# A change to a kernel

A Trainium2 kernel in raw Bass. Each change is traced through the code before it is run; then its result is given, and at the end why.

## The inputs

The reference program's inputs, by name, type and shape:

~~~text
x: float32 [4, 1024, 256]
ctx_1024: float32 [4, 77, 256]
mask_BxS_ff1: float32 [4, 1024]
mask_BxS2_ik0: int32 [4, 77]
L0_xattn_Ws: float32 [256, 256]
L0_xattn_W: float32 [256, 256]
L0_xattn_w: float32 [256, 1]
L0_xattn_b: float32 [1, 256]
L0_xattn_Wcw: float32 [1, 256]
L0_xattn_bcw: float32 [1]
L0_xattn_Wcb: float32 [1, 256]
L0_xattn_bcb: float32 [1]
L0_ffn_gate: float32 [256, 8]
L0_ffn_W1: float32 [8, 256, 1024]
L0_ffn_b1: float32 [8, 1024]
L0_ffn_W2: float32 [8, 1024, 256]
L0_ffn_b2: float32 [8, 256]
L0_ffn_Ws1: float32 [256, 1024]
L0_ffn_bs1: float32 [1024]
L0_ffn_Ws2: float32 [1024, 256]
L0_ffn_bs2: float32 [256]
~~~

## The kernel

This version passes the check below. Parts that the changes do not touch are left out, as marked.

~~~python
from contextlib import ExitStack
import concourse.bass as bass
from concourse import mybir
F32 = mybir.dt.float32
F32R = mybir.dt.float32r
BF16 = mybir.dt.bfloat16
I32 = mybir.dt.int32
U32 = mybir.dt.uint32
ALU = mybir.AluOpType
ACT = mybir.ActivationFunctionType
AX = mybir.AxisListType
P = 128
BANK = 512
EPS = 1e-5
NEG = 1e30
PAD = -3.0e38
CAP_FACTOR = 1.0
MIN_CAP = 8
RSQRT_MAGIC = 1597463007.0
FIRST_BIT = 29
BASE, TOP = 16512, 229344
EARLY_PAIR, LATE_SPLIT = 8, 8
FIRST_DIRECT = (4, 3, 3, 3, 2, 2, 2, 2)
AHEAD = 3
LAG = 2
LIST_FILL = (2, 3)
SPLIT_TERMS = ((1, 0), (0, 1), (0, 0))
ROUTE_PLACES = FIRST_BIT + 1 + 4
def tanh_blocks(B, UPB, C, T, G):
    rows = -(-T // G)
    blocks = []
    def block(units, k):
        pieces = [(r, G * k + r, c) for r in range(G) if G * k + r < T for c in range(C)]
        if len(units) == 1 or len(pieces) <= G:
            blocks.append((units, k, pieces))
        else:
            for c in range(C):
                blocks.append((units, k, [p for p in pieces if p[2] == c]))
# ... lines 39 to 53 left out
def direct_pieces(n, units, pieces):
    if n < len(FIRST_DIRECT):
        return FIRST_DIRECT[n]
    if len(units) > 1:
        return 1 if n % 3 == 0 and len(pieces) > 2 else 0
    return 1
def work_order(blocks, B, UPB, C, M, J, E, XB, NH):
    UNITS = B * UPB
    LAST = len(blocks)
    va, vb = UNITS - 2, UNITS - 1
    passes = len(SPLIT_TERMS) * C
    order, slots = [], {}
    starts = [min(n for n in range(LAST) if UPB * bb in blocks[n][0]) for bb in range(B)]
    ends_at = {v: max(n for n in range(LAST) if v in blocks[n][0]) for v in range(UNITS)}
    def at_slots(base, places, stages):
        for place, steps in zip(places, stages, strict=True):
            slots.setdefault(base + place, []).extend(steps)
    def pre(v):
        return [[("x_stats", v)], [("x_guess", v), ("x_newton", v)], [("x_norm", v)], [("x_turn", v, c) for c in range(C)],
                [("x_turned", v, c) for c in range(C)], *[[("project", v, co)] for co in range(C)],
                *[[("feat", v, co)] for co in range(C)]]
    def tail(v):
        return [[("rho_out", v)], [("rho_turn", v)], [("att_shift", v)], [("att_exp", v)], [("weigh", v, 0)],
                [("weigh", v, 1), ("gate_in", v)], [("gates", v)], [("y_guess", v), ("y_newton", v)],
                [("y_norm", v), ("store_xn2", v)], [("y_turn", v, c) for c in range(C)],
                *[[("y_turned", v, c)] for c in range(C)], [("whole", v)], [("logits", v)],
                [("logits_out", v), ("logits_turn", v)], [("logits_shift", v)]]
    def probs_of(v):
        return [[("logits_exp", v)], [("router", v)]]
    def down_ends(v):
        steps = [("down_end", v, half) for half in range(2)]
        steps.append(("store_out", v))
        if v + XB < UNITS:
            steps.append(("load_x", v + XB))
        return steps
# ... lines 89 to 106 left out
        before = starts[bb - 1]
# ... lines 108 to 119 left out
        begin, step = (starts[bb] + 15, 2.0) if bb + 1 < B else (starts[bb] + 14, 1.6)
# ... lines 121 to 126 left out
    def add(n):
        order.append(("add", n))
# ... lines 129 to 140 left out
    def fill(n=1):
        for _ in range(n):
            if filler:
                order.extend(filler.pop(0))
    def late_ffn(v):
        steps = []
        for m in range(M + 1):
            if m < M:
                steps.append([("up", v, m, 0, passes), ("gelu", v, m)])
            if m > 0:
                steps += [[("down", v, m - 1, 0, J // 2)], [("down", v, m - 1, J // 2, J)]]
        steps.append(down_ends(v))
        return steps
    filler += late_ffn(va) + late_ffn(vb)
    def split(ex):
        return [step for name in ("w1", "w2") for step in (("split_hi", name, ex), ("split_lo", name, ex))]
    end = tail(vb)
    end[7] = [("y_guess", vb), ("y_newton_last", vb)]
    order += [*end[0], *end[1], *end[2], ("att_exp", vb), ("logits_exp", va), *end[4], *end[5], *end[6], ("router", va), *end[7]]
# ... lines 160 to 165 left out
    order += [("exp_again",), *end[12], *end[14], *end[15], ("logits_exp", vb)]
    fill(1)
    order += [("router", vb)]
    order += [("values",), ("load_expert", 0), *split(0), ("load_expert", 1)]
    for hf in range(NH):
        order += [("probs_turn", hf), ("probs_out", hf)]
    for bit in range(FIRST_BIT, -1, -1):
# ... lines 173 to 185 left out
    for ex in range(2):
        order.append(("mark", ex))
        fill(LIST_FILL[ex])
        for q in range(4):
            order += [("mark_slots", ex, q), ("list", ex, q)]
        order += [("listed", ex), ("fold", ex), ("folded", ex), ("gather", ex)]
    order.append(("load_b2",))
    def turn_gathered(ex):
        return [step for c in range(C) for step in (("g_turn", ex, c), ("g_hi", ex, c), ("g_lo", ex, c))]
    def up(ex, m):
        return [("e_up", ex, m), ("e_gelu", ex, m), ("e_hi", ex, m), ("e_lo", ex, m)]
    fill(len(filler))
    order += turn_gathered(0)
    for m in range(LAG):
        order += up(0, m)
    order += split(1)
    for ex in range(E):
        for m in range(M):
            ahead = m + LAG
            if ahead < M:
                order += up(ex, ahead)
            elif ex + 1 < E:
                order += up(ex + 1, ahead - M)
            order.append(("e_down", ex, m))
            if m == 0 and ex + 2 < E:
                order += [("load_expert", ex + 2), ("mark", ex + 2)]
            if m < 4 and ex + 2 < E:
                order.append(("mark_slots", ex + 2, m))
            if m == 2 and ex + 1 < E:
                order += turn_gathered(ex + 1)
            if m == 4 and ex + 2 < E:
                order += [("list", ex + 2, q) for q in range(4)] + [("listed", ex + 2)]
            if m == 5 and ex + 2 < E:
                order += [("fold", ex + 2), ("folded", ex + 2), ("gather", ex + 2)]
        order += [("e_out", ex), ("scatter", ex)]
        if ex + 2 < E:
            order += split(ex + 2)
    return order
def xattn_moe_kernel(nc, x, ctx_rows, ctx_mask, Ws, W, w, b, Wcw, bcw, Wcb, bcb,
                     gate, W1, b1, W2, b2, Ws1, bs1, Ws2, bs2, out, xn2_dram):
    B, S, D = x.shape
    T = ctx_rows.shape[1]
    E, _, H = W1.shape
    C = D // P
    M = H // P
    TOK = BANK
    J = TOK // P
    UPB = S // TOK
    UNITS = B * UPB
    NTOK = B * S
    NT = NTOK // P
    CAP = max(MIN_CAP, int(CAP_FACTOR * NTOK / E))
    A = CAP // P
    G = 4
    I = -(-T // G)
    R = G * I
    ZB, XB, UR = 4, 6, 4
    WIDTH = UPB * TOK
    JT = P // E
    NH = NT // JT
    HC = 4
    NL = 3
    assert D % P == 0 and CAP == TOK and I <= 32 and NT % JT == 0 and NH == 2 and UNITS % 2 == 0 and P % E == 0
    with ExitStack() as ctx:
        cursor = [BASE]
        def sb(name, shape, dt=F32, at=None):
            n = 1
            for k in shape[1:]:
                n *= k
            where = cursor[0] if at is None else at
            if at is None:
                cursor[0] += -(-n * (2 if dt == BF16 else 4) // 32) * 32
            return nc.alloc_sbuf_tensor_at(name, shape, dt, offset=where)
# ... lines 259 to 267 left out
        ones = sb("ones", [P, P])
# ... lines 269 to 271 left out
        fold = sb("fold", [P, 32])
# ... lines 273 to 277 left out
        NV = M * E + M + 4 * C
# ... lines 279 to 287 left out
        scale = sb("scale", [P, 2, J])
# ... lines 289 to 305 left out
        score = sb("score", [P, NL, A])
# ... lines 307 to 324 left out
        x_at = cursor[0]
# ... lines 326 to 329 left out
        w1_s = [sb("w1_s0", [P, 2, C, H], F32R)]
        w2_s = [sb("w2_s0", [P, 2, M, D], F32R)]
        w1_raw = sb("w1_raw", [P, C, H])
        w2_raw = sb("w2_raw", [P, M, D])
        V = 5
# ... lines 335 to 343 left out
        hid = sb("hid", [P, HC, TOK])
        hid_s = sb("hid_s", [P, HC, 2, TOK], F32R)
        y = sb("y", [P, 2, A, D])
        assert cursor[0] <= early_end, (cursor[0], early_end)
        xg_s = sb("xg_s", [P, 2, 2, C, TOK], F32R, at=tr_at)
        w1_s.append(sb("w1_s1", [P, 2, C, H], F32R, at=ws1_at))
        w2_s.append(sb("w2_s1", [P, 2, M, D], F32R, at=ws1_at + 2 * C * H * 4))
        unit_bytes = J * D * 4
        assert ws1_at + 2 * (C * H + M * D) * 4 <= x_at + 2 * unit_bytes
        assert [v % XB for v in (UNITS - 2, UNITS - 1)] == [0, 1]
        xg = sb("xg", [P, 2, A, D], at=x_at + 2 * unit_bytes)
        b2_rep = sb("b2_rep", [P, E, D], at=x_at + 4 * unit_bytes)
        ctx_sb = setup[0:T, 0:B * D].rearrange("p (b d) -> p b d", b=B)
        txt_t = setup[:, B * D:B * D + C * B * T].rearrange("p (c n) -> p c n", c=C)
        wide = setup[:, 2048:2048 + 2 * C * P].rearrange("p (v c m) -> p v c m", v=2, c=C)
# ... lines 359 to 362 left out
        banks = [ctx.enter_context(nc.psum_tensor(f"bank{i}", [P, BANK], F32)) for i in range(8)]
        RHO, UP, DOWN, MISC = (0, 1), (2, 3), (4, 5), (6, 7)
        va, vb = UNITS - 2, UNITS - 1
        LIST, SLOTS = MISC
        TOTAL = RHO[0]
        tot_ps = banks[TOTAL]
        SUM = {0: (4, 5), 1: (0, 1)}
        out_rows = out.rearrange("b s d -> (b s) d")
        passes = len(SPLIT_TERMS) * C
        blocks = tanh_blocks(B, UPB, C, T, G)
        LAST = len(blocks)
        batch_end = [max(n for n in range(LAST) if blocks[n][0][0] // UPB == bb) for bb in range(B)]
        unit_end = [max(n for n in range(LAST) if v in blocks[n][0]) for v in range(UNITS)]
        order = work_order(blocks, B, UPB, C, M, J, E, XB, NH)
        EMPTIES = {
            "vec_out": lambda: UP[0], "txt_t": lambda c: DOWN[c], "txt_bias": lambda co: UP[co],
            "wide_out": lambda i: DOWN[i], "x_turned": lambda v, c: MISC[c], "feat": lambda v, co: MISC[co],
# ... lines 380 to 382 left out
            "left": lambda: TOTAL, "ranked": lambda name: TOTAL, "slots": lambda: MISC[0], "listed": lambda ex: LIST,
            "folded": lambda ex: SLOTS, "g_lo": lambda ex, c: MISC[c], "e_gelu": lambda ex, m: UP[m % 2],
        }
        BY_DMA = ("load_x", "load_expert", "load_b2", "store_xn2", "store_out", "gather", "scatter")
        count, at = {}, {}
        for step in order:
            kind, args = step[0], step[1:]
# ... lines 390 to 396 left out
        done_sem = {name: ctx.enter_context(nc.semaphore(name)) for name in count}
        final = {step[:3]: step for step in order if step[0] in ("up", "down")}
        def done(*step):
            name, n = at[step]
            return done_sem[name], n
        def signal(*step):
            return done_sem[at[step][0]]
        def semaphore(name):
            return ctx.enter_context(nc.semaphore(name))
        bank_empty = [done_sem[f"bank{i}_empty"] for i in range(8)]
        loaded = {name: semaphore(f"ld_{name}") for name in
# ... lines 408 to 410 left out
        xn2_stored = [semaphore(f"xn2_stored{v}") for v in range(UNITS)]
        stored = [semaphore(f"stored{v}") for v in range(UNITS)]
        gathered = [semaphore(f"gathered{k}") for k in range(2)]
        scattered = semaphore("scattered")
        consts = semaphore("consts")
        CONSTS = 11
        vector_link, pool_link = semaphore("vector_link"), semaphore("pool_link")
# ... lines 418 to 428 left out
        def x_rows(v):
            return x[v // UPB, (v % UPB) * TOK:(v % UPB + 1) * TOK, :].rearrange("(j p) d -> p j d", p=P)
        def bias_of(units, t, c):
            return txt_bias[:, c, units[0] // UPB * T + t:units[0] // UPB * T + t + 1]
        def feat_of(units, c):
            first = units[0] % UPB * TOK
            return feat[:, units[0] // UPB % 2, c, first:first + len(units) * TOK]
        block = ctx.enter_context(nc.Block())
        @block.sync
        def _(e):
            e.dma_start(x_ring[:, 0], x_rows(0)).then_inc(loaded["x0"], 16)
            e.dma_start(w_sb[:], W.rearrange("(c p) d -> p c d", p=P)).then_inc(loaded["w"], 16)
            e.dma_start(ctx_sb, ctx_rows.rearrange("b t d -> t b d")).then_inc(loaded["ctx"], 16)
            e.dma_start(ws_sb[:], Ws.rearrange("(c p) d -> p c d", p=P)).then_inc(loaded["ws"], 16)
            for name, src in vec_sources:
                e.dma_start(vec_rows[col[name]:col[name] + src.shape[0], :], src).then_inc(loaded[name], 16)
            e.dma_start(mask_i, ctx_mask.rearrange("b t -> (b t)").partition_broadcast(P)).then_inc(loaded["mask"], 16)
            e.dma_start(bc[:, 0:1], bcw.partition_broadcast(P)).then_inc(loaded["bcw"], 16)
            e.dma_start(bc[:, 1:2], bcb.partition_broadcast(P)).then_inc(loaded["bcb"], 16)
            e.dma_start(gate_sb[:], gate.rearrange("(c p) e -> p c e", p=P)).then_inc(loaded["gate"], 16)
            e.dma_start(bs2_rep[:], bs2.partition_broadcast(P)).then_inc(loaded["bs2"], 16)
            e.dma_start(x_ring[:, 1], x_rows(1)).then_inc(loaded["x1"], 16)
            e.dma_start(ws1_raw, Ws1.rearrange("(c p) h -> p c h", p=P)).then_inc(loaded["ws1"], 16)
            e.dma_start(ws2_sb[:], Ws2.rearrange("(m p) d -> p m d", p=P)).then_inc(loaded["ws2"], 16)
            for v in range(2, XB):
                e.dma_start(x_ring[:, v], x_rows(v)).then_inc(loaded[f"x{v}"], 16)
            for step in order:
                kind, args = step[0], step[1:]
                if kind == "store_xn2":
                    v, = args
                    e.wait_ge(*done("y_norm", v))
                    e.dma_start(xn2_dram[v * TOK:(v + 1) * TOK, :].rearrange("(j p) d -> p j d", p=P),
                                xn2[:, v % 2]).then_inc(xn2_stored[v], 16)
                elif kind == "store_out":
                    v, = args
                    rows = out[v // UPB, (v % UPB) * TOK:(v % UPB + 1) * TOK, :]
                    e.wait_ge(*done("down_end", v, 0))
                    e.wait_ge(*done("down_end", v, 1))
                    e.dma_start(rows.rearrange("(j p) d -> p j d", p=P), x_ring[:, v % XB]).then_inc(stored[v], 16)
                elif kind == "load_x":
                    v, = args
                    e.wait_ge(stored[v - XB], 16)
                    e.dma_start(x_ring[:, v % XB], x_rows(v)).then_inc(loaded[f"x{v}"], 16)
                elif kind == "load_expert":
                    ex, = args
                    if ex == 0:
                        e.wait_ge(*done("router", vb))
                        e.wait_ge(*done("tanh", LAST - 1))
                        e.wait_ge(*done("rho", LAST - 1))
                        e.wait_ge(*done("y_turned", vb, C - 1))
                        e.wait_ge(xn2_stored[vb], 16)
                    else:
                        e.wait_ge(*done("split_lo", "w1", ex - 1))
                    e.dma_start(w1_raw[:], W1[ex].rearrange("(c p) h -> p c h", p=P)).then_inc(loaded[f"w1_{ex}"], 16)
                    if ex > 0:
                        e.wait_ge(*done("split_lo", "w2", ex - 1))
                    e.dma_start(w2_raw[:], W2[ex].rearrange("(m p) d -> p m d", p=P)).then_inc(loaded[f"w2_{ex}"], 16)
                elif kind == "load_b2":
                    e.wait_ge(stored[4], 16)
                    e.wait_ge(stored[5], 16)
                    e.dma_start(b2_rep[:], b2.rearrange("e d -> (e d)").partition_broadcast(P)).then_inc(loaded["b2"], 16)
        @block.tensor
        def _(e):
            used = [0] * 8
            sums, begun = {}, set()
            left = {(v, r): sum(p[0] == r for units, _, pieces in blocks if v in units for p in pieces)
                    for v in range(UNITS) for r in range(G)}
            def take(bank):
                if used[bank]:
                    e.wait_ge(bank_empty[bank], used[bank])
                used[bank] += 1
                return banks[bank]
            def turn_four(dst, src, c):
                for j in range(J):
                    ins = e.transpose(dst[:, j * P:(j + 1) * P], src[:, j, c * P:(c + 1) * P], ident[:])
                return ins
            for step in order:
# ... lines 506 to 662 left out
                elif kind == "g_turn":
                    ex, c = args
                    e.wait_ge(gathered[ex % 2], 16 * A * (ex // 2 + 1))
                    turn_four(take(MISC[c]), xg[:, ex % 2], c).then_inc(signal(*step), 1)
                elif kind == "e_up":
                    ex, m = args
                    k = ex % 2
                    if m == 0:
                        e.wait_ge(*done("g_lo", ex, 0))
                        e.wait_ge(*done("g_lo", ex, C - 1))
                        e.wait_ge(*done("split_lo", "w1", ex))
                    dst = take(UP[m % 2])
                    for c in range(C):
                        for n, (i, j) in enumerate(SPLIT_TERMS):
                            ins = e.matmul(dst[:], w1_s[k][:, i, c, m * P:(m + 1) * P], xg_s[:, k, j, c, :],
                                           start=c == 0 and n == 0, stop=c == C - 1 and n == 2)
                    ins.then_inc(signal(*step), 1)
                elif kind == "e_down":
                    ex, m = args
                    k, h = ex % 2, m % HC
                    if m == 0:
                        e.wait_ge(*done("split_lo", "w2", ex))
                        sums = [take(bank) for bank in SUM[k]]
                    e.wait_ge(*done("e_lo", ex, m))
                    for a in range(A):
                        part = sums[a // 2][:, a % 2 * D:(a % 2 + 1) * D]
                        for n, (i, j) in enumerate(SPLIT_TERMS):
                            ins = e.matmul(part, hid_s[:, h, i, a * P:(a + 1) * P], w2_s[k][:, j, m, :],
                                           start=(m == 0 and n == 0 and a % 2 == 0), stop=(m == M - 1 and n == 2),
                                           skip_group_check=True)
                    ins.then_inc(signal(*step), 1)
        @block.scalar
        def _(e):
            for step in order:
# ... lines 697 to 740 left out
                    e.activation(u[:, m % UR], banks[UP[m % 2]][:], ACT.Gelu_apprx_tanh,
                                 bias=vec[:, col["bs1"] + m:col["bs1"] + m + 1]).then_inc(signal(*step), 1)
                elif kind == "split_hi":
                    name, ex = args
                    raw, parts = (w1_raw, w1_s[ex % 2]) if name == "w1" else (w2_raw, w2_s[ex % 2])
                    e.wait_ge(loaded[f"{name}_{ex}"], 16)
                    if ex == 1:
                        e.wait_ge(*done(*final["up", vb, M - 1]))
                        e.wait_ge(*done(*final["down", vb, M - 1]))
                        e.wait_ge(stored[va], 16)
                        e.wait_ge(stored[vb], 16)
                    elif ex > 1:
                        e.wait_ge(*done("e_down", ex - 2, M - 1))
                    e.activation(parts[:, 0], raw[:], ACT.Copy).then_inc(signal(*step), 1)
                elif kind == "g_hi":
                    ex, c = args
                    e.wait_ge(*done("g_turn", ex, c))
# ... lines 758 to 761 left out
                    else:
                        e.wait_ge(*done("e_up", ex - 2, M - 1))
                    e.activation(xg_s[:, ex % 2, 0, c, :], banks[MISC[c]][:], ACT.Copy).then_inc(signal(*step), 1)
                elif kind == "e_gelu":
                    ex, m = args
                    n, cb = ex * M + m, col["b1"] + ex * M + m
                    e.wait_ge(*done("e_up", ex, m))
                    if n >= HC:
                        e.wait_ge(*done("e_lo", (n - HC) // M, (n - HC) % M))
                    e.activation(hid[:, m % HC, :], banks[UP[m % 2]][:], ACT.Gelu_apprx_tanh,
                                 bias=vec[:, cb:cb + 1]).then_inc(signal(*step), 1)
                elif kind == "e_hi":
                    ex, m = args
                    n = ex * M + m
                    e.wait_ge(*done("e_gelu", ex, m))
                    if n >= HC:
                        e.wait_ge(*done("e_down", (n - HC) // M, (n - HC) % M))
                    e.activation(hid_s[:, m % HC, 0, :], hid[:, m % HC, :], ACT.Copy).then_inc(signal(*step), 1)
        @block.gpsimd
        def _(e):
            linked = 0
            def link(ins):
                nonlocal linked
                linked += 1
                ins.then_inc(pool_link, 1)
            e.memset(ident[:], 0.0).then_inc(consts, 1)
            e.wait_ge(consts, 1)
# ... lines 789 to 803 left out
            for step in order:
# ... lines 805 to 834 left out
                elif kind == "values":
# ... lines 836 to 844 left out
                    link(e.tensor_copy(vals[:, :, :, 2], probs[:]))
                    e.wait_ge(pool_link, linked)
                    link(e.tensor_tensor(rest[:], probs[:], vals[:, :, :, 2], ALU.subtract))
                    e.wait_ge(pool_link, linked)
                    link(e.tensor_copy(vals[:, :, :, 3], rest[:]))
                    e.wait_ge(pool_link, linked)
                    e.tensor_tensor(vals[:, :, :, 4], rest[:], vals[:, :, :, 3],
                                    ALU.subtract).then_inc(signal(*step), 1)
                elif kind == "split_lo":
                    name, ex = args
                    raw, parts = (w1_raw, w1_s[ex % 2]) if name == "w1" else (w2_raw, w2_s[ex % 2])
                    e.wait_ge(*done("split_hi", name, ex))
                    e.tensor_tensor(parts[:, 1], raw[:], parts[:, 0].bitcast(F32),
                                    ALU.subtract).then_inc(signal(*step), 1)
                elif kind == "gather":
                    ex, = args
                    e.wait_ge(*done("folded", ex))
                    if ex == 0:
                        e.wait_ge(stored[2], 16)
                        e.wait_ge(stored[3], 16)
                        for v in range(UNITS):
                            e.wait_ge(xn2_stored[v], 16)
                    elif ex > 1:
                        e.wait_ge(*done("g_turn", ex - 2, C - 1))
                    for a in range(A):
                        where = bass.IndirectOffsetOnAxis(idx[:, ex % NL, a:a + 1].bitcast(U32), 0)
                        e.indirect_dma_start(xg[:, ex % 2, a, :], None, xn2_dram[:, :], where).then_inc(gathered[ex % 2], 16)
                elif kind == "scatter":
                    ex, = args
                    if ex == 0:
                        for v in range(UNITS):
                            e.wait_ge(stored[v], 16)
                    else:
                        e.wait_ge(scattered, 16 * A * ex)
                    for a in range(A):
                        where = bass.IndirectOffsetOnAxis(idx[:, ex % NL, a:a + 1].bitcast(U32), 0)
                        e.wait_ge(done_sem["e_out"], A * ex + a + 1)
                        e.indirect_dma_start(out_rows, where, y[:, ex % 2, a, :], None,
                                             compute_op=ALU.add).then_inc(scattered, 16)
            e.wait_ge(scattered, 16 * A * E)
        @block.vector
        def _(e):
            linked = 0
            def link(ins):
                nonlocal linked
                linked += 1
                ins.then_inc(vector_link, 1)
            def normalise(src, dst, mean, factor):
                for j in range(J):
                    ins = e.tensor_scalar(dst[:, j, :], src[:, j, :], mean[:, j:j + 1], factor[:, j:j + 1], ALU.subtract, ALU.mult)
                return ins
            def rsqrt_guess(ry, ve):
                link(e.tensor_scalar(ry.bitcast(I32), ve.bitcast(I32), 1, None, ALU.logical_shift_right))
                e.wait_ge(vector_link, linked)
                return e.tensor_scalar(ry.bitcast(I32), ry.bitcast(I32), -1.0, RSQRT_MAGIC, ALU.mult, ALU.add)
            for step in order:
# ... lines 901 to 1277 left out
                elif kind == "g_lo":
# ... lines 1279 to 1281 left out
                    e.tensor_tensor(xg_s[:, ex % 2, 1, c, :], banks[MISC[c]][:], hi.bitcast(F32),
                                    ALU.subtract).then_inc(signal(*step), 1)
                elif kind == "e_lo":
                    ex, m = args
                    h = m % HC
                    e.wait_ge(*done("e_hi", ex, m))
                    e.tensor_tensor(hid_s[:, h, 1, :], hid[:, h, :], hid_s[:, h, 0, :].bitcast(F32),
                                    ALU.subtract).then_inc(signal(*step), 1)
                elif kind == "e_out":
                    ex, = args
                    k = ex % 2
                    e.wait_ge(*done("e_down", ex, M - 1))
                    if ex == 0:
                        e.wait_ge(loaded["b2"], 16)
                    elif ex > 1:
                        e.wait_ge(scattered, 16 * A * (ex - 1))
                    for a in range(A):
                        bank = SUM[k][a // 2]
                        ins = e.tensor_tensor(y[:, k, a, :], banks[bank][:, a % 2 * D:(a % 2 + 1) * D], b2_rep[:, ex, :], ALU.add)
                        if a % 2 == 1:
                            ins.then_inc(bank_empty[bank], 1)
                            e.wait_ge(bank_empty[bank], count[f"bank{bank}_empty"] + ex // 2 + 1)
                        else:
                            link(ins)
                            e.wait_ge(vector_link, linked)
                        e.tensor_scalar(y[:, k, a, :], y[:, k, a, :], score[:, ex % NL, a:a + 1], None,
                                        ALU.mult).then_inc(signal(*step), 1)
_INS = ['x', 'ctx_1024', 'mask_BxS2_ik0', 'L0_xattn_Ws', 'L0_xattn_W', 'L0_xattn_w', 'L0_xattn_b', 'L0_xattn_Wcw',
        'L0_xattn_bcw', 'L0_xattn_Wcb', 'L0_xattn_bcb', 'L0_ffn_gate', 'L0_ffn_W1', 'L0_ffn_b1', 'L0_ffn_W2',
        'L0_ffn_b2', 'L0_ffn_Ws1', 'L0_ffn_bs1', 'L0_ffn_Ws2', 'L0_ffn_bs2']
def kernel(**inputs):
# ... lines 1313 to 1317 left out
    arrays, args = {}, []
    for name in _INS:
        a = _np.ascontiguousarray(inputs[name])
        arrays[f"in_{name}_dram"] = a
        args.append(nc.dram_tensor(f"in_{name}_dram", a.shape, _mybir.dt.from_np(a.dtype), kind="ExternalInput").ap())
    shape = tuple(inputs['x'].shape)
    out = nc.dram_tensor("out_0_dram", shape, _mybir.dt.float32, kind="ExternalOutput").ap()
    xn2 = nc.dram_tensor("xn2_dram", (shape[0] * shape[1], shape[2]), _mybir.dt.float32, kind="Internal").ap()
# ... lines 1326 to 1329 left out
~~~

## The check

Each version is built for the chip and then run in the instruction-level simulator with its race detector on. The run must end, and the outputs must be finite and agree with the reference within bounds. A version can fail by a data race, a semaphore race, a deadlock, NaN or inf, wrong values, a read of memory that it has not written, or a refusal by the build. The simulator fills memory that was never written with NaN and refuses most reads of bytes that still belong to an earlier tile.

## Change 1, to the kernel above

~~~diff
--- before.py
+++ after.py
@@ -23,6 +23,7 @@
 FIRST_DIRECT = (4, 3, 3, 3, 2, 2, 2, 2)
 AHEAD = 3
 LAG = 2
+B2_ROWS = 33
 LIST_FILL = (2, 3)
 SPLIT_TERMS = ((1, 0), (0, 1), (0, 0))
 ROUTE_PLACES = FIRST_BIT + 1 + 4
@@ -57,7 +58,7 @@
     if len(units) > 1:
         return 1 if n % 3 == 0 and len(pieces) > 2 else 0
     return 1
-def work_order(blocks, B, UPB, C, M, J, E, XB, NH):
+def work_order(blocks, B, UPB, C, M, J, E, A, XB, NH):
     UNITS = B * UPB
     LAST = len(blocks)
     va, vb = UNITS - 2, UNITS - 1
@@ -152,8 +153,8 @@
         steps.append(down_ends(v))
         return steps
     filler += late_ffn(va) + late_ffn(vb)
-    def split(ex):
-        return [step for name in ("w1", "w2") for step in (("split_hi", name, ex), ("split_lo", name, ex))]
+    def split(name, ex, h):
+        return [("split_hi", name, ex, h), ("split_lo", name, ex, h)]
     end = tail(vb)
     end[7] = [("y_guess", vb), ("y_newton_last", vb)]
     order += [*end[0], *end[1], *end[2], ("att_exp", vb), ("logits_exp", va), *end[4], *end[5], *end[6], ("router", va), *end[7]]
@@ -166,7 +167,9 @@
     order += [("exp_again",), *end[12], *end[14], *end[15], ("logits_exp", vb)]
     fill(1)
     order += [("router", vb)]
-    order += [("values",), ("load_expert", 0), *split(0), ("load_expert", 1)]
+    order += [("values",), ("load_w1", 0), ("load_w2", 0)]
+    order += [step for name in ("w1", "w2") for h in range(2) for step in split(name, 0, h)]
+    order += [("load_w1", 1), ("load_w2", 1), ("b2_rows",), ("load_b2",), ("split_b2",)]
     for hf in range(NH):
         order += [("probs_turn", hf), ("probs_out", hf)]
     for bit in range(FIRST_BIT, -1, -1):
@@ -189,7 +192,6 @@
         for q in range(4):
             order += [("mark_slots", ex, q), ("list", ex, q)]
         order += [("listed", ex), ("fold", ex), ("folded", ex), ("gather", ex)]
-    order.append(("load_b2",))
     def turn_gathered(ex):
         return [step for c in range(C) for step in (("g_turn", ex, c), ("g_hi", ex, c), ("g_lo", ex, c))]
     def up(ex, m):
@@ -198,7 +200,6 @@
     order += turn_gathered(0)
     for m in range(LAG):
         order += up(0, m)
-    order += split(1)
     for ex in range(E):
         for m in range(M):
             ahead = m + LAG
@@ -206,20 +207,44 @@
                 order += up(ex, ahead)
             elif ex + 1 < E:
                 order += up(ex + 1, ahead - M)
-            order.append(("e_down", ex, m))
-            if m == 0 and ex + 2 < E:
-                order += [("load_expert", ex + 2), ("mark", ex + 2)]
-            if m < 4 and ex + 2 < E:
-                order.append(("mark_slots", ex + 2, m))
-            if m == 2 and ex + 1 < E:
-                order += turn_gathered(ex + 1)
-            if m == 4 and ex + 2 < E:
-                order += [("list", ex + 2, q) for q in range(4)] + [("listed", ex + 2)]
-            if m == 5 and ex + 2 < E:
-                order += [("fold", ex + 2), ("folded", ex + 2), ("gather", ex + 2)]
-        order += [("e_out", ex), ("scatter", ex)]
-        if ex + 2 < E:
-            order += split(ex + 2)
+            if m < M - 1:
+                order.append(("e_down", ex, m))
+            else:
+                order += [step for a in range(A) for step in (("e_sum", ex, a), ("e_out", ex, a))]
+                order.append(("scatter", ex))
+            after, next_but_one = ex + 1 < E, ex + 2 < E
+            if m == 0:
+                if after:
+                    order += split("w1", ex + 1, 0)
+                if next_but_one:
+                    order.append(("mark", ex + 2))
+            elif m == 1:
+                if after:
+                    order += split("w1", ex + 1, 1)
+                if next_but_one:
+                    order += [("load_w1", ex + 2), ("mark_slots", ex + 2, 0)]
+            elif m == 2:
+                if next_but_one:
+                    order.append(("mark_slots", ex + 2, 1))
+                if after:
+                    order += turn_gathered(ex + 1)
+            elif m == 3:
+                if next_but_one:
+                    order += [("mark_slots", ex + 2, 2), ("mark_slots", ex + 2, 3)]
+            elif m == 4:
+                if next_but_one:
+                    order += [("list", ex + 2, q) for q in range(4)]
+                if after:
+                    order += split("w2", ex + 1, 0)
+                if next_but_one:
+                    order.append(("listed", ex + 2))
+            elif m == 5:
+                if next_but_one:
+                    order.append(("fold", ex + 2))
+                if after:
+                    order += split("w2", ex + 1, 1)
+                if next_but_one:
+                    order += [("load_w2", ex + 2), ("folded", ex + 2), ("gather", ex + 2)]
     return order
 def xattn_moe_kernel(nc, x, ctx_rows, ctx_mask, Ws, W, w, b, Wcw, bcw, Wcb, bcb,
                      gate, W1, b1, W2, b2, Ws1, bs1, Ws2, bs2, out, xn2_dram):
@@ -344,6 +369,8 @@
         hid = sb("hid", [P, HC, TOK])
         hid_s = sb("hid_s", [P, HC, 2, TOK], F32R)
         y = sb("y", [P, 2, A, D])
+        b2_s = sb("b2_s", [B2_ROWS, E * D], F32R)
+        one_rows = sb("one_rows", [B2_ROWS, P], F32R)
         assert cursor[0] <= early_end, (cursor[0], early_end)
         xg_s = sb("xg_s", [P, 2, 2, C, TOK], F32R, at=tr_at)
         w1_s.append(sb("w1_s1", [P, 2, C, H], F32R, at=ws1_at))
@@ -352,7 +379,7 @@
         assert ws1_at + 2 * (C * H + M * D) * 4 <= x_at + 2 * unit_bytes
         assert [v % XB for v in (UNITS - 2, UNITS - 1)] == [0, 1]
         xg = sb("xg", [P, 2, A, D], at=x_at + 2 * unit_bytes)
-        b2_rep = sb("b2_rep", [P, E, D], at=x_at + 4 * unit_bytes)
+        b2_raw = sb("b2_raw", [B2_ROWS, E * D], at=x_at + 4 * unit_bytes)
         ctx_sb = setup[0:T, 0:B * D].rearrange("p (b d) -> p b d", b=B)
         txt_t = setup[:, B * D:B * D + C * B * T].rearrange("p (c n) -> p c n", c=C)
         wide = setup[:, 2048:2048 + 2 * C * P].rearrange("p (v c m) -> p v c m", v=2, c=C)
@@ -373,7 +400,7 @@
         LAST = len(blocks)
         batch_end = [max(n for n in range(LAST) if blocks[n][0][0] // UPB == bb) for bb in range(B)]
         unit_end = [max(n for n in range(LAST) if v in blocks[n][0]) for v in range(UNITS)]
-        order = work_order(blocks, B, UPB, C, M, J, E, XB, NH)
+        order = work_order(blocks, B, UPB, C, M, J, E, A, XB, NH)
         EMPTIES = {
             "vec_out": lambda: UP[0], "txt_t": lambda c: DOWN[c], "txt_bias": lambda co: UP[co],
             "wide_out": lambda i: DOWN[i], "x_turned": lambda v, c: MISC[c], "feat": lambda v, co: MISC[co],
@@ -383,7 +410,7 @@
             "left": lambda: TOTAL, "ranked": lambda name: TOTAL, "slots": lambda: MISC[0], "listed": lambda ex: LIST,
             "folded": lambda ex: SLOTS, "g_lo": lambda ex, c: MISC[c], "e_gelu": lambda ex, m: UP[m % 2],
         }
-        BY_DMA = ("load_x", "load_expert", "load_b2", "store_xn2", "store_out", "gather", "scatter")
+        BY_DMA = ("load_x", "load_w1", "load_w2", "load_b2", "store_xn2", "store_out", "gather", "scatter")
         count, at = {}, {}
         for step in order:
             kind, args = step[0], step[1:]
@@ -433,6 +460,12 @@
         def feat_of(units, c):
             first = units[0] % UPB * TOK
             return feat[:, units[0] // UPB % 2, c, first:first + len(units) * TOK]
+        def halves(name, ex, h):
+            raw, parts = (w1_raw, w1_s[ex % 2]) if name == "w1" else (w2_raw, w2_s[ex % 2])
+            n = raw.shape[1] // 2
+            return raw[:, h * n:(h + 1) * n], [parts[:, i, h * n:(h + 1) * n] for i in range(2)]
+        def down_of(ex, m):
+            return ("e_down", ex, m) if m < M - 1 else ("e_sum", ex, A - 1)
         block = ctx.enter_context(nc.Block())
         @block.sync
         def _(e):
@@ -469,7 +502,7 @@
                     v, = args
                     e.wait_ge(stored[v - XB], 16)
                     e.dma_start(x_ring[:, v % XB], x_rows(v)).then_inc(loaded[f"x{v}"], 16)
-                elif kind == "load_expert":
+                elif kind == "load_w1":
                     ex, = args
                     if ex == 0:
                         e.wait_ge(*done("router", vb))
@@ -478,15 +511,18 @@
                         e.wait_ge(*done("y_turned", vb, C - 1))
                         e.wait_ge(xn2_stored[vb], 16)
                     else:
-                        e.wait_ge(*done("split_lo", "w1", ex - 1))
+                        e.wait_ge(*done("split_lo", "w1", ex - 1, 1))
                     e.dma_start(w1_raw[:], W1[ex].rearrange("(c p) h -> p c h", p=P)).then_inc(loaded[f"w1_{ex}"], 16)
+                elif kind == "load_w2":
+                    ex, = args
                     if ex > 0:
-                        e.wait_ge(*done("split_lo", "w2", ex - 1))
+                        e.wait_ge(*done("split_lo", "w2", ex - 1, 1))
                     e.dma_start(w2_raw[:], W2[ex].rearrange("(m p) d -> p m d", p=P)).then_inc(loaded[f"w2_{ex}"], 16)
                 elif kind == "load_b2":
-                    e.wait_ge(stored[4], 16)
-                    e.wait_ge(stored[5], 16)
-                    e.dma_start(b2_rep[:], b2.rearrange("e d -> (e d)").partition_broadcast(P)).then_inc(loaded["b2"], 16)
+                    e.wait_ge(*done("b2_rows"))
+                    for row_of in (0, B2_ROWS - 1):
+                        e.dma_start(b2_raw[row_of:row_of + 1, :],
+                                    b2.rearrange("e d -> (e d)").unsqueeze(0)).then_inc(loaded["b2"], 16)
         @block.tensor
         def _(e):
             used = [0] * 8
@@ -670,26 +706,37 @@
                     if m == 0:
                         e.wait_ge(*done("g_lo", ex, 0))
                         e.wait_ge(*done("g_lo", ex, C - 1))
-                        e.wait_ge(*done("split_lo", "w1", ex))
+                        e.wait_ge(*done("split_lo", "w1", ex, 0))
+                        e.wait_ge(*done("split_lo", "w1", ex, 1))
                     dst = take(UP[m % 2])
                     for c in range(C):
                         for n, (i, j) in enumerate(SPLIT_TERMS):
                             ins = e.matmul(dst[:], w1_s[k][:, i, c, m * P:(m + 1) * P], xg_s[:, k, j, c, :],
                                            start=c == 0 and n == 0, stop=c == C - 1 and n == 2)
                     ins.then_inc(signal(*step), 1)
-                elif kind == "e_down":
-                    ex, m = args
+                elif kind in ("e_down", "e_sum"):
+                    ex, n = args
+                    m = n if kind == "e_down" else M - 1
                     k, h = ex % 2, m % HC
                     if m == 0:
-                        e.wait_ge(*done("split_lo", "w2", ex))
-                        sums = [take(bank) for bank in SUM[k]]
+                        e.wait_ge(*done("split_lo", "w2", ex, 0))
+                        e.wait_ge(*done("split_lo", "w2", ex, 1))
+                        if ex == 0:
+                            e.wait_ge(*done("split_b2"))
+                        if ex < 2:
+                            sums_of = [take(bank) for bank in SUM[k]]
+                        else:
+                            e.wait_ge(*done("e_out", ex - 2, A - 1))
+                            sums_of = [banks[bank] for bank in SUM[k]]
+                        for a in range(A):
+                            e.matmul(sums_of[a // 2][:, a % 2 * D:(a % 2 + 1) * D], one_rows[:], b2_s[:, ex * D:(ex + 1) * D],
+                                     start=a % 2 == 0, stop=False, skip_group_check=True)
                     e.wait_ge(*done("e_lo", ex, m))
-                    for a in range(A):
-                        part = sums[a // 2][:, a % 2 * D:(a % 2 + 1) * D]
+                    for a in range(A) if kind == "e_down" else (n,):
+                        part = sums_of[a // 2][:, a % 2 * D:(a % 2 + 1) * D]
                         for n, (i, j) in enumerate(SPLIT_TERMS):
                             ins = e.matmul(part, hid_s[:, h, i, a * P:(a + 1) * P], w2_s[k][:, j, m, :],
-                                           start=(m == 0 and n == 0 and a % 2 == 0), stop=(m == M - 1 and n == 2),
-                                           skip_group_check=True)
+                                           start=False, stop=(m == M - 1 and n == 2), skip_group_check=True)
                     ins.then_inc(signal(*step), 1)
         @block.scalar
         def _(e):
@@ -741,17 +788,19 @@
                     e.activation(u[:, m % UR], banks[UP[m % 2]][:], ACT.Gelu_apprx_tanh,
                                  bias=vec[:, col["bs1"] + m:col["bs1"] + m + 1]).then_inc(signal(*step), 1)
                 elif kind == "split_hi":
-                    name, ex = args
-                    raw, parts = (w1_raw, w1_s[ex % 2]) if name == "w1" else (w2_raw, w2_s[ex % 2])
+                    name, ex, h = args
+                    raw, parts = halves(name, ex, h)
                     e.wait_ge(loaded[f"{name}_{ex}"], 16)
                     if ex == 1:
                         e.wait_ge(*done(*final["up", vb, M - 1]))
                         e.wait_ge(*done(*final["down", vb, M - 1]))
                         e.wait_ge(stored[va], 16)
                         e.wait_ge(stored[vb], 16)
+                    elif ex > 1 and name == "w1":
+                        e.wait_ge(*done("e_up", ex - 2, M - 1))
                     elif ex > 1:
-                        e.wait_ge(*done("e_down", ex - 2, M - 1))
-                    e.activation(parts[:, 0], raw[:], ACT.Copy).then_inc(signal(*step), 1)
+                        e.wait_ge(*done("e_sum", ex - 2, A - 1))
+                    e.activation(parts[0], raw, ACT.Copy).then_inc(signal(*step), 1)
                 elif kind == "g_hi":
                     ex, c = args
                     e.wait_ge(*done("g_turn", ex, c))
@@ -775,8 +824,17 @@
                     n = ex * M + m
                     e.wait_ge(*done("e_gelu", ex, m))
                     if n >= HC:
-                        e.wait_ge(*done("e_down", (n - HC) // M, (n - HC) % M))
+                        e.wait_ge(*done(*down_of((n - HC) // M, (n - HC) % M)))
                     e.activation(hid_s[:, m % HC, 0, :], hid[:, m % HC, :], ACT.Copy).then_inc(signal(*step), 1)
+                elif kind == "e_out":
+                    ex, a = args
+                    bank = banks[SUM[ex % 2][a // 2]]
+                    e.wait_ge(*done("e_sum", ex, a))
+                    e.wait_ge(*done("folded", ex))
+                    if ex > 1:
+                        e.wait_ge(scattered, 16 * A * (ex - 1))
+                    e.activation(y[:, ex % 2, a, :], bank[:, a % 2 * D:(a % 2 + 1) * D], ACT.Identity,
+                                 scale=score[:, ex % NL, a:a + 1]).then_inc(signal(*step), 1)
         @block.gpsimd
         def _(e):
             linked = 0
@@ -850,16 +908,23 @@
                     e.wait_ge(pool_link, linked)
                     e.tensor_tensor(vals[:, :, :, 4], rest[:], vals[:, :, :, 3],
                                     ALU.subtract).then_inc(signal(*step), 1)
-                elif kind == "split_lo":
-                    name, ex = args
-                    raw, parts = (w1_raw, w1_s[ex % 2]) if name == "w1" else (w2_raw, w2_s[ex % 2])
-                    e.wait_ge(*done("split_hi", name, ex))
-                    e.tensor_tensor(parts[:, 1], raw[:], parts[:, 0].bitcast(F32),
+                elif kind == "b2_rows":
+                    e.wait_ge(stored[4], 16)
+                    e.wait_ge(stored[5], 16)
+                    e.memset(b2_raw[:], 0.0).then_inc(signal(*step), 1)
+                elif kind == "split_b2":
+                    last_row = slice(B2_ROWS - 1, B2_ROWS)
+                    e.tensor_copy(one_rows[:], ones[0:B2_ROWS, :])
+                    e.wait_ge(loaded["b2"], 32)
+                    link(e.tensor_copy(b2_s[:], b2_raw[:]))
+                    e.wait_ge(pool_link, linked)
+                    e.tensor_tensor(b2_s[last_row, :], b2_raw[last_row, :], b2_s[last_row, :].bitcast(F32),
                                     ALU.subtract).then_inc(signal(*step), 1)
                 elif kind == "gather":
                     ex, = args
                     e.wait_ge(*done("folded", ex))
                     if ex == 0:
+                        e.wait_ge(*done("split_b2"))
                         e.wait_ge(stored[2], 16)
                         e.wait_ge(stored[3], 16)
                         for v in range(UNITS):
@@ -878,7 +943,7 @@
                         e.wait_ge(scattered, 16 * A * ex)
                     for a in range(A):
                         where = bass.IndirectOffsetOnAxis(idx[:, ex % NL, a:a + 1].bitcast(U32), 0)
-                        e.wait_ge(done_sem["e_out"], A * ex + a + 1)
+                        e.wait_ge(*done("e_out", ex, a))
                         e.indirect_dma_start(out_rows, where, y[:, ex % 2, a, :], None,
                                              compute_op=ALU.add).then_inc(scattered, 16)
             e.wait_ge(scattered, 16 * A * E)
@@ -1287,25 +1352,11 @@
                     e.wait_ge(*done("e_hi", ex, m))
                     e.tensor_tensor(hid_s[:, h, 1, :], hid[:, h, :], hid_s[:, h, 0, :].bitcast(F32),
                                     ALU.subtract).then_inc(signal(*step), 1)
-                elif kind == "e_out":
-                    ex, = args
-                    k = ex % 2
-                    e.wait_ge(*done("e_down", ex, M - 1))
-                    if ex == 0:
-                        e.wait_ge(loaded["b2"], 16)
-                    elif ex > 1:
-                        e.wait_ge(scattered, 16 * A * (ex - 1))
-                    for a in range(A):
-                        bank = SUM[k][a // 2]
-                        ins = e.tensor_tensor(y[:, k, a, :], banks[bank][:, a % 2 * D:(a % 2 + 1) * D], b2_rep[:, ex, :], ALU.add)
-                        if a % 2 == 1:
-                            ins.then_inc(bank_empty[bank], 1)
-                            e.wait_ge(bank_empty[bank], count[f"bank{bank}_empty"] + ex // 2 + 1)
-                        else:
-                            link(ins)
-                            e.wait_ge(vector_link, linked)
-                        e.tensor_scalar(y[:, k, a, :], y[:, k, a, :], score[:, ex % NL, a:a + 1], None,
-                                        ALU.mult).then_inc(signal(*step), 1)
+                elif kind == "split_lo":
+                    name, ex, h = args
+                    raw, parts = halves(name, ex, h)
+                    e.wait_ge(*done("split_hi", name, ex, h))
+                    e.tensor_tensor(parts[1], raw, parts[0].bitcast(F32), ALU.subtract).then_inc(signal(*step), 1)
 _INS = ['x', 'ctx_1024', 'mask_BxS2_ik0', 'L0_xattn_Ws', 'L0_xattn_W', 'L0_xattn_w', 'L0_xattn_b', 'L0_xattn_Wcw',
         'L0_xattn_bcw', 'L0_xattn_Wcb', 'L0_xattn_bcb', 'L0_ffn_gate', 'L0_ffn_W1', 'L0_ffn_b1', 'L0_ffn_W2',
         'L0_ffn_b2', 'L0_ffn_Ws1', 'L0_ffn_bs1', 'L0_ffn_Ws2', 'L0_ffn_bs2']
~~~

### Trace

1. Hunks in order.
 - `B2_ROWS = 33`; `work_order` gains `A`; `split` goes by halves `h`.
 - `load_expert` becomes `load_w1`/`load_w2`. `b2_rows`, `load_b2`, `split_b2` move before `probs_turn`.
 - The expert loop spreads the splits; the last `e_down` becomes `e_sum`/`e_out` pairs per `a`.
 - SBUF: `b2_s`, `one_rows`; `b2_rep` becomes `b2_raw`.
 - `BY_DMA`, `halves` and `down_of` change, as do the sync loads.
 - Tensor: `e_up` waits, bias matmuls into `SUM` banks, `start=False`.
 - Scalar: `split_hi` waits, `e_hi` via `down_of`, new `e_out`.
 - GpSimd: `split_lo` leaves; `b2_rows`, `split_b2` arrive; the scatter wait changes.
 - Vector: `e_out` leaves with its b2, scattered and bank increments; `split_lo` arrives.

2. Sizes. Sizes. C is 2 (`C = D // P`, D = 256). J = A = 4. The assert puts `va`, `vb` on slots 0 and 1; 8 units fit, giving E = 8. `b2_raw` takes 8*256*4 = 8192 bytes, two ring units of 4096, in slots 4 and 5, as `b2_rep` did. `b2_s` adds 8192 bytes and `one_rows` 512. The lines that set `early_end` are left out, so no total can be formed.

3. Bias values. Who writes rows 1 to 31 of `b2_raw`? `e.memset(b2_raw[:], 0.0)` does, after `stored[4]` and `stored[5]`. The DMAs wait `done("b2_rows")` and fill rows 0 and 32; `loaded["b2"], 32` takes both in full. The copy makes row 0 the high part. Row 32 is high, then `raw - high` after a `pool_link` wait. Ones times the 33 rows gives high + low. Row 32 starts a quadrant. The values are right.

4. `e.tensor_copy(one_rows[:], ...)` carries no increment. The tensor engine waits `split_b2`, posted by a later GpSimd instruction. The Trainium skill (GPSIMD Engine Reference) has each core take instruction N+1 only after its share of N, and completion needs all eight cores. Thus the final increment covers the ones.

5. Could `one_rows` overwrite an early buffer? The `b2_s` copy follows `loaded["b2"]`, whose DMA is issued after `load_w1` 0 on sync, with its waits on `tanh`, `rho`, `y_turned` and `xn2_stored[vb]`. The `one_rows` copy precedes that wait. What shares its bytes is among the lines left out, so this remains open.

6. Could `b2_rows` deadlock? It waits for units 4 and 5; if their work sat in `filler` behind it, sync would block in `load_b2`. The visible additions to `filler` are units 6 and 7 only. Earlier filler is left out. No cycle is shown.

7. Weight buffers. `load_w1` 2 waits `split_lo w1 1 1`, the last read of the raw tile. `split_hi` w1 for ex = 2 waits `e_up 0, M-1`; w2 waits `e_sum 0, 3`. Those are the last readers of each `w?_s[0]`. For ex = 1 all four old waits remain. `halves` cuts w1 at c = 1 and w2 at M/2, and together they cover everything. `e_up` and `e_down` at m = 0 wait both halves. Closed.

8. Accumulation bits at m = 0: a = 0 has `start=True` and clears bank 4's bits on the written quadrants; a = 1 has `start=False`, its columns are clear, so it overwrites. a = 2, 3 do the same in bank 5. Later terms accumulate. No clear happens afterwards. In `for a in range(A) if kind == "e_down" else (n,)` the iterable is evaluated before the inner `n` rebinds.

9. Bank counts. ex = 0 takes 4, 5; ex = 1 takes 0, 1. From ex = 2 on, `take` is bypassed and `e_out(ex - 2, 3)` is awaited, so the missing `bank_empty` increments have no waiter. For ex = 2 that is after the last read of bank 5; the reads of bank 4 precede it on the same FIFO. Closed.

10. `score[:, ex % NL]` was read on Vector, now on Scalar. Is it overwritten by `folded(ex + 3)` too early? For ex = 0, `folded(3)` follows tensor `fold(3)`, after `e_down(1, 5)`. Before that, `e_down(1, 2)` waits `e_lo(1, 2)`, behind `e_hi(1, 2)` on Scalar, behind all four `e_out(0, a)`. Scalar is strict FIFO. Ordered.

11. `y[:, 0]` for ex = 2: Scalar waits `scattered, 16*4*1 = 64`. Scatter 1 itself waits for 64 before it issues, so its partial increments cannot fill that count. Scatter waits each `e_out(ex, a)`. Closed.

12. Final sums in one bank. The order gives e_sum 0, e_out 0, e_sum 1, e_out 1, and so on, but on two queues. Tensor, ex = 0: `e_sum(0, 0)` writes bank 4 columns 0:256 and increments. Its next step, `e_sum(0, 1)`, has only `e.wait_ge(*done("e_lo", ex, m))`, already met by the same wait in e_sum 0. It writes bank 4 columns 256:512 at once. Scalar: `e.wait_ge(*done("e_sum", ex, a))` releases `e_out(0, 0)`, which reads bank 4 columns 0:256 on the same 128 partitions.

13. Does anything keep those two apart? `e_sum(0, 1)` waits for no `e_out`, and `take` runs only at m = 0. `e_out(0, 0)` waits `folded(0)`, long done by then, and no e_sum beyond its own. The columns are disjoint, but the Trainium skill (PSUM, Partial Sum Buffer) says that a TensorE write and a ScalarE read in one bank and quadrant collide even at disjoint columns, are not arbitrated, and must be guarded by bank. The old Vector `e_out` waited for the whole last `e_down`, so it never met this. The pair recurs at a = 2, 3 in bank 5, and in banks 0, 1 for odd ex.

14. Between banks: `e_out(0, 1)` reads bank 4 while e_sum 2 writes bank 5, which is harmless.

15. Weighing. The certain fault is the unordered pair `e_out(ex, 0)` and `e_sum(ex, 1)` in one bank, present for every expert and likely to overlap, since three matmuls follow directly on the increment. The overlay of `one_rows`, space and the early filler are only possible. The forecast is a PSUM bank conflict reported as a data race.

Verdict before the run: it fails with a data race (chance of passing: 12 in 100).

### Result

The version failed with a data race.

~~~text
PsumBankConflict: PSUM bank conflict (core 0): Activation READ(bank4) and the earlier PE WRITE(bank4) both use PSUM bank 4, partitions 0-31, and nothing orders them: the earlier instruction is PE instruction #2527 and engine Activation is only synchronized with PE instructions through #2524.
Prior Instruction I-3450 :  PE Matmult out=[dt.float32@bank4_set+256:[[512, 128], [1, 256]]] in=[dt.float32r@w2_s0_115_set+1792:[[4096, 128], [1, 256]], dt.float32r@hid_s_128_set+3200:[[4096, 128], [1, 128]]] start_tensor_calc=False stop_tensor_calc=True tile_size=(128, 128) tile_position=(0, 0)  update:S[e_sum]++1
Current Instruction I-6095 : ACT Activation wait:S[bank7_empty]>=34 out=[dt.float32@y_129_set:[[2048, 128], [1, 256]]] in=[dt.float32@bank4_set:[[512, 128], [1, 256]], 0, dt.float32@score_97_set:[[12, 128], [1, 1]], 0] func=ActivationFunctionType.Identity  update:S[e_out]++1
~~~

## Trying a fix

Steps 12 and 13 found this: PE #2527 is the last of the three `e_sum(0, 1)` matmuls at `bank4_set+256`, while `e_out(0, 0)` is ordered only through #2524, the end of `e_sum(0, 0)`. Each read must await its bank's odd `e_sum`; this keeps the overlap between banks.

~~~diff
--- before.py
+++ after.py
@@ -830,5 +830,5 @@
                     ex, a = args
                     bank = banks[SUM[ex % 2][a // 2]]
-                    e.wait_ge(*done("e_sum", ex, a))
+                    e.wait_ge(*done("e_sum", ex, a // 2 * 2 + 1))
                     e.wait_ge(*done("folded", ex))
                     if ex > 1:
~~~

Blocks 0 and 1 now await `e_sum` 1, blocks 2 and 3 await `e_sum` 3, so each bank has its last write before its first read. Reuse already waits for `e_out(ex - 2, A - 1)`. No `e_sum` waits for an `e_out` of its own expert, so no cycle arises. No count or space changes. What remains is a later fault hidden by the early stop, in experts from 1 on or in the rounded values. Chance of passing: 85 in 100.

The patched version passed the check.

The run confirms that ordering each `e_out` after the last write to its bank is enough for the check; the patched version was not run on a chip. The patch cures the fault: both reads of a bank now follow both of its final `e_sum` writes. It gives up the split within a bank, since `e_out(ex, 0)` can no longer run beside `e_sum(ex, 1)`. The overlap between the two banks stays.

## Why change 1 failed

The deciding rule stands in the Trainium skill's PSUM page: accesses by two engines need ordering per bank and quadrant, not per column. Before the change, the Vector `e_out` waited for `e_down(ex, M - 1)`, whose increment came after all four blocks, so both banks were complete before the first read.

A chip would be harmed wherever the accesses overlap: the skill reports `PSUM_COLLISION`, status 1004, and mostly wrong read data.

The trace in hindsight. The forecast was right. Steps 12 and 13 decided it: they name the bank, the disjoint column halves, the already met wait of `e_sum(0, 1)` and the too narrow wait of `e_out(0, 0)`.

Step 5 (overlay of `one_rows`), the space total in step 2 and the early filler in step 6 rested on left-out lines. The patched version keeps those allocations and that order, so its build and run settle them for the check. Step 10 also leans on unseen `folded` lines for who writes `score`. No second fault was asserted, and none showed once the wait was widened.

To carry over. When a bank's evacuation is split into column pieces or moved to another engine, check that each read is ordered, one way or the other, against every matmul into the same bank and quadrant, not just against those into its own columns. Here the reads wait for the last matmul into the bank; a later matmul that waits for the read would satisfy the rule as well.
